# A change to a kernel

A Trainium2 kernel in Tile. Each change is traced through the code before it is run; then its result is given, and at the end why.

## The inputs

From the reference program:

~~~python
kernel_name = 'mk_adaln_attn_ffn_d2_seqx_r4_9a46e1'
~~~

The reference program's inputs, by name, type and shape:

~~~text
x: float32 [8, 512, 256]
cond_512: float32 [8, 128]
itok_BxS_0_999: int32 [8, 512]
itok_BxS_0_4: int32 [8, 512]
cond_64: float32 [8, 64]
fside_Bx32_0: float32 [8, 32]
mask_BxS_ik0: int32 [8, 512]
L0_cond_k_aff_w: float32 [256, 128]
L0_cond_k_aff_b: float32 [256]
L0_cond_k_w: float32 [256, 256]
L0_cond_k_b: float32 [256]
L0_cond_o_aff_w: float32 [256, 128]
L0_cond_o_aff_b: float32 [256]
L0_cond_o_w: float32 [256, 256]
L0_cond_o_b: float32 [256]
L0_attn_w_qkv: float32 [768, 256]
L0_attn_b_qkv: float32 [768]
L0_attn_w1_write: float32 [64, 256]
L0_attn_w2_write: float32 [64, 256]
L0_attn_w1_read: float32 [64, 256]
L0_attn_w2_read: float32 [64, 256]
L0_attn_w_out: float32 [256, 256]
L0_attn_b_out: float32 [256]
L0_attn_decay_logits: float32 [16]
L0_attn_bias_scale: float32 [16]
L0_cond2_pw_g: float32 [250, 256]
L0_cond2_pw_b: float32 [250, 256]
L0_cond2_cp_g: float32 [5, 256]
L0_cond2_cp_b: float32 [5, 256]
L0_cond2_tm_g: float32 [5, 256]
L0_cond2_tm_b: float32 [5, 256]
L0_cond2_ms_g: float32 [3, 256]
L0_cond2_ms_b: float32 [3, 256]
L0_cond2_mem_W1: float32 [128, 256]
L0_cond2_mem_b1: float32 [256]
L0_cond2_mem_W2: float32 [256, 256]
L0_cond2_mem_b2: float32 [256]
L0_cond2_mem_g: float32 [256]
L0_cond2_mem_be: float32 [256]
L0_cond2_noi_W1: float32 [64, 256]
L0_cond2_noi_b1: float32 [256]
L0_cond2_noi_W2: float32 [256, 256]
L0_cond2_noi_b2: float32 [256]
L0_cond2_noi_g: float32 [256]
L0_cond2_noi_be: float32 [256]
L0_cond2_res_W1: float32 [32, 256]
L0_cond2_res_b1: float32 [256]
L0_cond2_res_W2: float32 [256, 256]
L0_cond2_res_b2: float32 [256]
L0_cond2_res_g: float32 [256]
L0_cond2_res_be: float32 [256]
L0_cond2_int_W1: float32 [1536, 256]
L0_cond2_int_b1: float32 [256]
L0_cond2_int_W2: float32 [256, 256]
L0_cond2_int_b2: float32 [256]
L0_cond2_int_g: float32 [256]
L0_cond2_int_be: float32 [256]
L0_cond2_aw: float32 [6]
L0_ffn_Wr: float32 [256, 8]
L0_ffn_br: float32 [8]
L0_ffn_W1: float32 [8, 256, 1024]
L0_ffn_b1: float32 [8, 1024]
L0_ffn_W2: float32 [8, 1024, 256]
L0_ffn_b2: float32 [8, 256]
L1_cond_down_project: float32 [256, 64]
L1_cond_down_gamma: float32 [128, 64]
L1_cond_down_beta: float32 [128, 64]
L1_cond_up_project: float32 [64, 256]
L1_cond_up_gamma: float32 [128, 256]
L1_cond_up_beta: float32 [128, 256]
L1_attn_Wq: float32 [256, 256]
L1_attn_bq: float32 [256]
L1_attn_Wk: float32 [256, 256]
L1_attn_bk: float32 [256]
L1_attn_Wv: float32 [256, 256]
L1_attn_bv: float32 [256]
L1_attn_Wo: float32 [256, 256]
L1_attn_bo: float32 [256]
L1_attn_orf: float32 [64, 16]
L1_cond2_W_dec: float32 [128, 7710]
L1_cond2_b_dec: float32 [7710]
L1_cond2_V: float32 [30, 256]
L1_ffn_weight_q: int8 [256, 256]
L1_ffn_weight_scale: float32 [256]
L1_ffn_bias: float32 [256]
~~~

## The kernel

This version passes the check below. Parts that the changes do not touch are left out, as marked.

~~~python
import itertools
from contextlib import ExitStack
import numpy as np
import concourse.bass as bass
import concourse.tile as tile
from concourse import mybir
from concourse._compat import with_exitstack
from concourse.masks import make_identity
F32 = mybir.dt.float32
BF16 = mybir.dt.bfloat16
I32 = mybir.dt.int32
I8 = mybir.dt.int8
# ... lines 13 to 15 left out
P = 128
NB = 8
S = 512
NT = 4
D = 256
H = 16
# ... lines 22 to 25 left out
CAP = 80
# ... lines 27 to 29 left out
def rev6(t):
    n = t.shape[1]
    return bass.AP(t.tensor, t.offset + 5, [list(t.ap[0]), [6, n], [-1, 6]])
@with_exitstack
def tile_kernel(ctx: ExitStack, tc: tile.TileContext, t, out):
    nc = tc.nc
    glob = ctx.enter_context(tc.tile_pool(name="glob", bufs=1))
    dram = ctx.enter_context(tc.tile_pool(name="dram", bufs=1, space=bass.MemoryType.DRAM))
    def pool(ctx, name, bufs=1, side="left", space=None):
        kw = {} if space is None else dict(space=space)
        return ctx.enter_context(tc.tile_pool(name=name, bufs=bufs, side=side, reuse_waits="tile", **kw))
    PSUM = bass.MemoryType.PSUM
    pinned = [None]
    def pin(ins):
        if pinned[0] is not None:
            tc.add_manual_dep(ins.ins, pinned[0].ins.name,
                              mybir.DependencyInfo(mybir.DependencyClass.NoSync,
# ... lines 47 to 52 stand in the diff
        pin(nc.tensor.transpose(*a))
    ident = glob.tile([P, P], F32, tag="ident", name="ident")
    make_identity(nc, ident)
    sT = glob.tile([P, NB], F32, tag="sT", name="sT")
    nc.sync.dma_start(out=sT, in_=t["sT"])
# ... lines 58 to 61 left out
    def load(pool, name, shape, view=None, dt=F32):
        w = pool.tile(shape, dt, tag="w_" + name, name="w_" + name)
        nc.sync.dma_start(out=w, in_=t[name] if view is None else view)
        return w
# ... lines 66 to 73 left out
    def layernorm_stats(wk, xs, n=P):
# ... lines 75 to 81 left out
        nc.scalar.activation(rs[:n, :m], mv[:n, :m, 1], AF.Sqrt, bias=eps5[:n])
        nc.vector.reciprocal(rs[:n, :m], rs[:n, :m])
        return [(mv[:n, i, 0:1], rs[:n, i:i + 1]) for i in range(m)]
    def stage_a1(ctx):
        cp = pool(ctx, "a1c")
        wk = pool(ctx, "a1w", 2)
        xp = pool(ctx, "a1x", 1, "right")
# ... lines 89 to 98 left out
        kaff = load(xp, "ck_affT", [P, D])
        kaffb = load(xp, "ck_affb", [P, 2])
        kwT = load(xp, "ck_wT", [P, 2, D], rows(t["ck_wT"], 2))
        kb = load(xp, "ck_b", [P, 2])
        xT0 = load_xT(0)
        oaff = load(xp, "co_affT", [P, D])
        oaffb = load(xp, "co_affb", [P, 2])
        owT = load(xp, "co_wT", [P, 2, D], rows(t["co_wT"], 2))
        ob = load(xp, "co_b", [P, 2])
        dlp = load(xp, "dlp", [P, 4])
        bsp = load(xp, "bsp", [P, 4])
        dl = bc(cp, "dl", H)
        eps8 = cp.tile([P, 1], F32, tag="eps8", name="eps8")
        nc.vector.memset(eps8, 1e-8)
        def style(nm, aff, affb, wT):
# ... lines 114 to 132 stand in the diff
            yield dm
        style_k, style_o = style("k", kaff, kaffb, kwT), style("o", oaff, oaffb, owT)
        st_k = next(style_k)
        def scaled(b, tag, w, st):
            o = xp.tile([P, 2, D], F32, tag=tag, bufs=1, name=f"{tag}{b}")
            for c in range(2):
                (nc.vector if b < 2 else nc.gpsimd).tensor_scalar(o[:, c], w[:, c], st[:, c, b:b + 1], None, ALU.mult)
# ... lines 140 to 147 stand in the diff
        raw = xp.tile([P, H, 64], F32, tag="raw", name="raw")
        nc.vector.tensor_copy(raw.rearrange("p h n -> p (h n)"), eq[:, 16:17].to_broadcast([P, H * 64]))
        rawv = raw.rearrange("p h (g t) -> p g h t", t=4)
        e5 = xp.tile([P, 2], F32, tag="e5", name="e5")
        nc.vector.tensor_reduce(e5[:, 0:1], eq[:, 0:4], AX.X, ALU.add)
        nc.vector.tensor_reduce(e5[:, 1:2], eq[:, 8:8 + NSL], AX.X, ALU.add)
        othL = xp.tile([P, 32, 4], BF16, tag="othL", name="othL")
        othR = xp.tile([P, P, 4], BF16, tag="othR", name="othR")
        nc.vector.tensor_scalar(othL, eq[:, 0:4].unsqueeze(1).to_broadcast([P, 32, 4]), e5[:, 0:1], 1e30,
                                ALU.subtract, ALU.mult)
        nc.vector.tensor_copy(othR, eq[:, 0:4].unsqueeze(1).to_broadcast([P, P, 4]))
# ... lines 159 to 163 left out
        pick = xp.tile([P, NSL, 64], BF16, tag="pick", name="pick")
        nc.vector.tensor_tensor(pick, othRf.rearrange("p (s q) -> p s q", q=64),
                                eq[:, 8:8 + NSL].unsqueeze(2).to_broadcast([P, NSL, 64]), ALU.add)
# ... lines 167 to 171 left out
        g16 = [slice(32 * j, 32 * j + 16) for j in range(NT)]
        g32 = [slice(32 * j, 32 * j + 32) for j in range(NT)]
        h64 = [slice(64 * a, 64 * a + 64) for a in range(2)]
        ys = []
        for i in range(2):
            y = xp.tile([P, 2, 1 + S], F32, tag=f"y{i}", name=f"y{i}")
            nc.vector.memset(y[:, :, 0:1], 0.0)
            ys.append(y)
        class Cond:
            def __init__(self, b):
                self.b = b
                self.T, self.Tb, self.Vt, self.C, self.E = {}, {}, {}, {}, {}
            def load(self):
                b = self.b
                self.xT = load_xT(b) if b else xT0
                self.wm = scaled(b, "wm", kwT, st_k) if b else wm0
            def keys(self, oc):
                b = self.b
                if oc == 0:
                    self.kxF = xp.tile([P, 2, S], F32, tag="big", bufs=2, name=f"kxF{b}")
                ps = mm("kx_ps")
                for c in range(2):
                    pmm(ps, self.wm[:, c, oc * P:(oc + 1) * P], self.xT[:, c], start=c == 0, stop=c == 1)
                nc.scalar.activation(self.kxF[:, oc], ps, AF.Identity, bias=kb[:, oc:oc + 1], scale=dmk[:, oc, b:b + 1])
                if oc == 1:
                    kxd = dr.tile([D, S], F32, tag="kxd", name=f"kxd{b}")
                    ond = self.ond = dr.tile([D, S], F32, tag="ond", name=f"ond{b}")
                    nc.sync.dma_start(out=rows(kxd, 2), in_=self.kxF)
                    self.kxv = kxd.rearrange("(h d) s -> d h s", d=DH)
                    self.onv = ond.rearrange("(h d) s -> d h s", d=DH)
            def raws(self, u):
                for j in range(NT):
                    lo = j * P + u * 64
                    nc.sync.dma_start(out=raw[g16[j]], in_=self.kxv[:, :, lo:lo + 64])
            def spread(self, u):
                T = self.T[u] = xp.tile([P, 2 * NSL, 64], F32, tag="T", bufs=2, name="T")
                Tb = self.Tb[u] = xp.tile([P, 2 * NSL, 64], BF16, tag="Tb", bufs=1, name="Tb")
                nc.scalar.copy(T.rearrange("p g (h t) -> p g h t", t=4), rawv)
                nc.gpsimd.tensor_copy(Tb, T)
            def turned(self, u):
                T = self.T[u]
                Vt = self.Vt[u] = xp.tile([P, NSL, P], F32, tag="Vt", bufs=2, name="Vt")
                for half in range(2):
                    ps = mm("Vt_ps")
                    for i in range(4):
                        ptr(ps[:, i * P:(i + 1) * P], T[:, (half * 4 + i) * 2:(half * 4 + i) * 2 + 2].rearrange("p g r -> p (g r)"), ident)
                    nc.scalar.copy(Vt[:, half * 4:half * 4 + 4].rearrange("p s e -> p (s e)"), ps)
            def gram(self, ps, M):
                for sl in range(NSL):
                    for a in range(2):
                        for j in range(NT):
                            m = M[g16[j], 2 * sl + a]
                            pmm(ps[j][h64[a], sl * 64:(sl + 1) * 64], m, m, start=False, stop=sl == NSL - 1)
            def largest(self, u):
                mx = xp.tile([P, NT, NSL], F32, tag="kmx", bufs=2, name="kmx")
                ps = [ps_qk.tile([P, S], F32, tag="qk", name="ks_b") for j in range(NT)]
                for j in range(NT):
                    pmm(ps[j], othLf[g32[j]], othRf[g32[j]], start=True, stop=False)
                self.gram(ps, self.Tb[u])
                for j in range(NT):
                    nc.vector.tensor_reduce(mx[:, j], ps[j].rearrange("p (s q) -> p s q", q=64), AX.X, ALU.max)
                nc.vector.tensor_scalar(nmk[:, :, 8:8 + NSL], mx, -1.0, None, ALU.mult)
            def shift(self, u):
                pst = ps_mm.tile([P, S], BF16, tag="mm", name="nmk_t")[:, :P]
                ptr(pst, nmk.rearrange("p j e -> p (j e)"), identb)
                MT = xp.tile([P, P], BF16, tag="MT", bufs=2, name="MT")
                nc.scalar.copy(MT, pst)
                C = self.C[u] = []
                for a in range(2):
                    c = xp.tile([P, NSL, 64], BF16, tag=f"C{a}", bufs=1, name=f"C{a}")
                    nc.gpsimd.tensor_tensor(c, pick, MT[:, h64[a]].unsqueeze(1).to_broadcast([P, NSL, 64]), ALU.mult)
                    C.append(c.rearrange("p s q -> p (s q)"))
            def weights(self, u):
                ps = [ps_qk.tile([P, S], F32, tag="qk", name="ks_f") for j in range(NT)]
                for a in range(2):
                    for j in range(NT):
                        pmm(ps[j][h64[a]], bothf[g32[j]], self.C[u][a][g32[j]], start=True, stop=False)
                self.gram(ps, self.T[u])
                for j in range(NT):
                    self.E[j] = xp.tile([P, S], F32, tag="kE", bufs=4, name="kE")
                    self.latest = nc.scalar.activation(self.E[j], ps[j], AF.Exp, scale=DH ** -0.5)
            def out(self, u, a):
                if a == 0:
                    self.on = xp.tile([P, H * 64], F32, tag="on", bufs=1, name="on").rearrange("p (h n) -> p h n", h=H)
                on, Vt, E = self.on, self.Vt[u], self.E
                ps = mm("ko_ps")
                for sl in range(NSL):
                    for j in range(NT):
                        pmm(ps[g32[j], sl * 64:(sl + 1) * 64], Vt[h64[a], sl, g32[j]],
# ... lines 261 to 266 stand in the diff
                nc.vector.tensor_tensor(zv[:, :, 0:DH], zv[:, :, 0:DH],
                                        rz.unsqueeze(2).to_broadcast([P, 16, DH]), ALU.mult)
                z2 = xp.tile([P, S], F32, tag="z2", bufs=1, name="z2")
                nc.vector.transpose(z2, z)
                nc.gpsimd.tensor_copy(on.rearrange("p h (s a t) -> p s a h t", a=2, t=4)[:, :, a],
                                      z2.rearrange("p (s h t) -> p s h t", s=NSL, t=4))
                if a == 1:
                    for j in range(NT):
                        lo = j * P + u * 64
                        nc.sync.dma_start(out=self.onv[:, :, lo:lo + 64], in_=on[g16[j]])
            def back(self):
# ... lines 278 to 280 left out
                self.wo = scaled(b, "wo", owT, st_o)
            def result(self, oc):
                b = self.b
                ps = mm("y_ps")
                for c in range(2):
                    pmm(ps, self.wo[:, c, oc * P:(oc + 1) * P], self.oT[:, c], start=c == 0, stop=c == 1)
                nc.vector.tensor_scalar(ys[b % 2][:, oc, 1:1 + S], ps, dmo[:, oc, b:b + 1],
                                        ob[:, oc:oc + 1], ALU.mult, ALU.add)
        conds = {}
        def cond(b):
            if b not in conds:
                conds[b] = Cond(b)
            return conds[b]
        c0, c1 = cond(0), cond(1)
        c0.load()
# ... lines 296 to 301 stand in the diff
        wB = load(xp, "wvl", [P, 2, 512], rows(t["wvl"], 2))
        bv = bc(cp, "bv", D)
        wqp = load(xp, "wqp", [P, 2, 512], rows(t["wqp"], 2))
        wkp = load(xp, "wkp", [P, 2, 512], rows(t["wkp"], 2))
        bqp = load(xp, "bqp", [P, 4])
        bkp = load(xp, "bkp", [P, 4])
        bout = bc(cp, "bout", D)
        wout = load(cp, "wout", [P, 2, D], rows(t["wout"], 2))
        for i, nm in enumerate(("pid", "cid", "mid")):
            nc.sync.dma_start(out=ids[:, i], in_=t[nm])
# ... lines 312 to 314 left out
        def ln_sigmoid(name, l, n):
            o = cp.tile([P, n], F32, tag=name, name=name)
            sp = wk.tile([P, H], F32, tag="sp", name="sp")[:, :n]
            nc.scalar.activation(sp, l, AF.Abs)
            nc.scalar.activation(sp, sp, AF.Exp, scale=-1.0)
# ... lines 320 to 323 left out
        def by_row(name, spans):
            m = wk.tile([P, 4, 32], F32, tag="byrow", name="byrow")
            nc.vector.memset(m, 0.0)
            for lo, hi, v in spans:
                nc.vector.memset(m[:, :, lo:hi], v)
# ... lines 329 to 339 left out
        far = cp.tile([P, 4], F32, tag="far", name="far")
        wt = cp.tile([P, H, P], F32, tag="wt", name="wt")
        ramps = xp.tile([P, NT * 2 * H, 6], F32, tag="L", name="ramps", bufs=1).rearrange("p n e -> p (n e)")
# ... lines 343 to 351 left out
        def decays():
# ... lines 353 to 367 left out
            yield
        lines = []
        for i in range(2):
            sl = xp.tile([P, NT, 4, 32], F32, tag=f"ln{i}", name=f"ln{i}")
            nc.gpsimd.memset(sl, 0.0)
            lines.append(sl)
        vones = []
        for i in range(2):
            v1 = cp.tile([P, NT, H, 32], F32, tag=f"v1_{i}", name=f"v1_{i}")
            nc.gpsimd.memset(v1, 0.0)
            nc.gpsimd.memset(v1[:, :, :, 16:17], 1.0)
            vones.append(v1)
        above = cp.tile([P, NT * P], BF16, tag="above", name="above")
# ... lines 381 to 387 left out
        for i in range(2):
            nm = cp.tile([P, NT, 4, 32], BF16, tag=f"nm{i}", name=f"nm{i}")
            nc.gpsimd.memset(nm, 0.0)
            nmaxs.append(nm)
        maxs = []
        for i in range(2):
            mx = cp.tile([P, 4, 16], F32, tag=f"mx{i}", name=f"mx{i}")
            nc.gpsimd.memset(mx, -3e38)
            maxs.append(mx)
        def points(b):
            y = ys[b % 2]
            v1 = vones[b % 2]
            pts = xp.tile([P, 2, NT * 2 * H, 4], F32, tag="big", bufs=2, name="pts")
            for j in range(NT):
                lo = 1 + j * P
                psb = mm("vl_ps")
                for c in range(2):
                    pmm(psb[:, :448], y[:, c, lo:lo + P], wB[:, c, :448], start=c == 0, stop=c == 1)
                for c in range(2):
                    pmm(psb[:, 448:], y[:, c, lo - 1:lo - 1 + P], wB[:, c, 448:], start=c == 0, stop=c == 1)
# ... lines 408 to 410 left out
                nc.scalar.copy(pts[:, :, j * 2 * H:(j + 1) * 2 * H],
                               psb[:, D:].rearrange("p (a h d) -> p a h d", a=2, d=4))
                if j < NT - 1:
                    yield
# ... lines 415 to 421 stand in the diff
                else:
                    eng.tensor_tensor(o[:, :, 3:5], u[:, :, 1:2].to_broadcast([P, NL, 2]), v[:, :, 2:4], ALU.mult)
# ... lines 424 to 438 stand in the diff
            yield
# ... lines 440 to 456 stand in the diff
                for j in range(NT):
                    pmm(ps[:, j * P:(j + 1) * P], sl[:, j].rearrange("p h e -> p (h e)"), ident,
                        start=False, stop=j == NT - 1)
                if q:
                    nc.scalar.activation(qt0, ps, AF.Identity, bias=bqp[:, g:g + 1], scale=sq[:, g:g + 1])
                    for dst, src, n in ((0, 1, 2), (3, 3, 1)):
                        nc.gpsimd.tensor_tensor(
# ... lines 464 to 477 stand in the diff
                self.q = wk.tile([P, S], BF16, tag="qb", name="qb", bufs=1)
                self.k = wk.tile([P, S], BF16, tag="kb", name="kb", bufs=1)
                nc.scalar.copy(self.q, qt0)
                nc.scalar.copy(self.k, kts)
                self.mx = maxs[hg % 2]
                self.nm = nmaxs[hg % 2]
            def first(self, gs):
                q, k, mx = self.q, self.k, self.mx
                r16 = {g: slice(32 * g, 32 * g + 16) for g in gs}
                tl = lambda j: slice(j * P, (j + 1) * P)
                bank = lambda nm: {g: ps_qk.tile([P, S], F32, tag="qk", name=nm) for g in gs}
                d = bank("mx_d")
                for g in gs:
                    pmm(d[g], identb, above, start=True, stop=False)
                for j in range(NT):
                    for g in gs:
                        pmm(d[g][:, tl(j)], q[r16[g], tl(j)], k[r16[g], tl(j)], start=False, stop=j == 3)
                for g in gs:
                    nc.vector.tensor_reduce(mx[:, g, 0:4], d[g].rearrange("p (j k) -> p j k", k=P), AX.X, ALU.max)
                o = bank("mx_o")
                for g in gs:
                    pmm(o[g][:, 0:3 * P], q[r16[g], tl(3)], k[r16[g], 0:3 * P], start=True, stop=True)
                for g in gs:
                    nc.vector.tensor_reduce(mx[:, g, 7:8], o[g][:, :3 * P], AX.X, ALU.max)
            def second(self, gs):
                q, k, mx = self.q, self.k, self.mx
                r16 = {g: slice(32 * g, 32 * g + 16) for g in gs}
                tl = lambda j: slice(j * P, (j + 1) * P)
                o = {g: ps_qk.tile([P, S], F32, tag="qk", name="mx_m") for g in gs}
                for g in gs:
                    pmm(o[g][:, 0:P], q[r16[g], tl(1)], k[r16[g], 0:P], start=True, stop=False)
                for g in gs:
                    pmm(o[g][:, P:3 * P], q[r16[g], tl(2)], k[r16[g], 0:2 * P], start=False, stop=True)
                for g in gs:
                    nc.vector.tensor_reduce(mx[:, g, 5:14:4],
                                            o[g][:, :3 * P].rearrange("p (j k) -> p j k", k=P), AX.X, ALU.max)
            def done(self):
                nm, mx = self.nm, self.mx
                nc.vector.tensor_tensor(mx[:, :, 6], mx[:, :, 9], mx[:, :, 13], ALU.max)
# ... lines 517 to 522 stand in the diff
                mt = wk.tile([P, S], BF16, tag="mt", name="mt")
                nc.scalar.copy(mt, ps)
                return mt
        r32 = [slice(32 * g, 32 * g + 32) for g in range(4)]
        r16 = [slice(32 * g, 32 * g + 16) for g in range(4)]
        tl = lambda k: slice(k * P, (k + 1) * P)
# ... lines 529 to 533 left out
        class Heads:
            def __init__(self, b, hg, tabs, AO, mt):
                self.b, self.hg, self.tabs, self.AO, self.mt = b, hg, tabs, AO, mt
                self.d, self.o, self.ed, self.eo = {}, {}, {}, {}
            def incidence(self, gs):
                qt0, qts, ktc, kts, kt1 = self.tabs
                for g in gs:
                    self.d[g] = ps_sd.tile([P, S], F32, tag="sd", name="sd")
                return [[((self.d[g][:, tl(k)], ktc[r32[g], tl(k)], qt0[r32[g], tl(k)]),
                          dict(start=k == 0, stop=k == 3)) for g in gs] for k in range(NT)]
            def decay(self, gs):
                for g in gs:
                    d3 = self.d[g].rearrange("p (k q) -> p k q", q=P)
                    nc.vector.tensor_tensor(d3, d3, wt[:, self.hg * 4 + g].unsqueeze(1).to_broadcast([P, NT, P]),
                                            ALU.mult)
            def scores(self, gs):
                qt0, qts, ktc, kts, kt1 = self.tabs
                kw = dict(skip_group_check=True, start=False)
                return [[((self.d[g], onesb[r32[g]], self.mt[r32[g]]), dict(stop=False, **kw)) for g in gs]] + \
                    [[((self.d[g][:, tl(k)], kts[r16[g], tl(k)], qt0[r16[g], tl(k)]), dict(stop=k == 3, **kw))
                      for g in gs] for k in range(NT)]
            def weights(self, gs):
                for g in gs:
                    e = self.ed[g] = wk.tile([P, NT, P], F32, tag="ed", name="ed", bufs=6)
                    nc.scalar.activation(e.rearrange("p k q -> p (k q)"), self.d.pop(g), AF.Exp)
                    zeroed.append(nc.gpsimd.affine_select(
                        e, e, pattern=[[0, NT], [1, P]], compare_op=ALU.is_ge, fill=0.0, base=0,
                        channel_multiplier=-1))
            def left(self, gs, part):
                qt0, qts, ktc, kts, kt1 = self.tabs
                mt = self.mt
                o = self.o = {g: ps_qk.tile([P, S], F32, tag="qk", name=f"o{part}") for g in gs}
                if part == 0:
                    return [
                        [((o[g][:, 0:3 * P], onesb[r32[g]], mt[r32[g], P:]), dict(start=True, stop=False)) for g in gs],
                        [((o[g][:, 0:P], kts[r32[g], 0:P], qts[r32[g], 0:P]), dict(start=False, stop=False)) for g in gs],
                        [((o[g][:, P:3 * P], kt1[r32[g], :], qts[r32[g], P:3 * P]), dict(start=False, stop=True)) for g in gs]]
                return [
                    [((o[g][:, 0:2 * P], onesb[r32[g]], mt[r32[g], 2 * P:]), dict(start=True, stop=False)) for g in gs],
                    [((o[g][:, 2 * P:3 * P], onesb[r32[g]], mt[r32[g], 3 * P:]), dict(start=False, stop=False)) for g in gs],
                    [((o[g][:, 0:2 * P], kts[r32[g], P:2 * P], qts[r32[g], P:3 * P]), dict(start=False, stop=False)) for g in gs],
                    [((o[g][:, 2 * P:3 * P], kts[r32[g], 2 * P:3 * P], qts[r32[g], 3 * P:]), dict(start=False, stop=True)) for g in gs]]
            def left_weights(self, gs, part):
                for g in gs:
                    e = self.eo[g, part] = wk.tile([P, 3 * P], F32, tag="eo", name="eo", bufs=10)
                    nc.scalar.activation(e, self.o[g][:, :3 * P], AF.Exp)
            def values(self):
                v1 = vones[self.b % 2]
                av = ps_qk.tile([P, S], F32, tag="qk", name="av")
                ed, eo = self.ed, self.eo
                for k, lo, hi, src, first, last in (
# ... lines 585 to 591 left out
                    for g in range(4):
                        pmm(av[r32[g], lo * P:hi * P], v1[:, k, self.hg * 4 + g], src(g), start=first, stop=last)
                self.avs = wk.tile([P, S], F32, tag="avs", name="avs", bufs=1)
                nc.vector.tensor_copy(self.avs, av)
            def gather(self):
# ... lines 597 to 602 left out
                nc.vector.reciprocal(rd, pv4[:, :, :, 16])
                nc.vector.tensor_tensor(
                    AO[:, :, hg * 64:(hg + 1) * 64].rearrange("p j (g d) -> p j g d", g=4),
                    pv4[:, :, :, 0:DH], rd.unsqueeze(3).to_broadcast([P, NT, 4, DH]), ALU.mult)
        def residual(b):
# ... lines 608 to 614 stand in the diff
            for c in range(2):
                ps = mm("ao_t")
                for j in range(NT):
                    ptr(ps[:, j * P:(j + 1) * P], AO[:, j, c * P:(c + 1) * P], ident)
                nc.scalar.copy(aT[:, c], ps)
            yield
            for j in range(NT):
# ... lines 622 to 624 left out
                nc.vector.tensor_tensor(xr[:, j], xr[:, j], ps[:, :D], ALU.add)
                if j == 1:
                    yield
            stored.append(nc.sync.dma_start(out=rows(x1d[b], NT), in_=xr))
            yield
        def states():
# ... lines 631 to 634 left out
            cols = lambda lo, k: small[:, lo:lo + k * NB].rearrange("p (k b) -> p k b", b=NB)
            sv, hid, hex_, vT = cols(0, 3), cols(64, 6), cols(128, 6), cols(192, 6)
            w1 = xp.tile([P, 4, D], F32, tag="Vt", name="mw1", bufs=2)
            vec = [raw.rearrange("p h n -> p (h n)")[:NB].rearrange("p (i f) -> p i f", f=D),
                   xp.tile([P, 4, D], F32, tag="on", bufs=1, name="mvec")[:NB],
                   xp.tile([P, 4, D], F32, tag="T", bufs=2, name="mvec")[:NB]]
# ... lines 641 to 644 left out
            w2 = []
            for u, (nm, k, src) in enumerate(zip(names, rows_in, ("sT", "c64T", "fsT"))):
                nc.sync.dma_start(out=sv[:k, u], in_=t[src])
                nc.sync.dma_start(out=w1[:k, u], in_=t[nm + "_W1"])
                w = xp.tile([P, 2, D], F32, tag="kE", bufs=4, name="mw2_" + nm)
                nc.sync.dma_start(out=w, in_=rows(t[nm + "_W2"], 2))
                w2.append(w)
                for i, q in enumerate(("_b2", "_g", "_be")):
                    nc.sync.dma_start(out=vec[u][:, i], in_=t[nm + q].partition_broadcast(NB))
            iwa = xp.tile([P, 4, D], F32, tag="T", bufs=2, name="iwa")
# ... lines 655 to 657 left out
            for _ in range(6):
                yield
# ... lines 660 to 668 left out
            nc.vector.tensor_tensor(hid, ps[:, :6 * NB].rearrange("p (q b) -> p q b", b=NB),
                                    b1.unsqueeze(2).to_broadcast([P, 6, NB]), ALU.add)
            nc.scalar.activation(hex_, hid, AF.Exp, scale=-1.0)
            yield
# ... lines 673 to 681 left out
            yield
            for us in ((0, 1), (2,)):
                ps = mm("mo_ps")
                for i, u in enumerate(us):
                    for c in range(2):
                        pmm(ps[:NB, i * D:(i + 1) * D], hid[:, 2 * u + c], w2[u][:, c], start=c == 0, stop=c == 1)
                for i, u in enumerate(us):
                    nc.vector.tensor_tensor(vec[u][:, 0], vec[u][:, 0], ps[:NB, i * D:(i + 1) * D], ALU.add)
            yield
# ... lines 691 to 695 left out
            yield
            yield
# ... lines 698 to 701 left out
            yield
# ... lines 703 to 709 left out
            yield
        A, B = (0, 1), (2, 3)
        units, tabs = {}, {}
        steps = [(b, g) for b in range(NB) for g in range(4)]
        def take(gen, n=1):
            for _ in range(n):
                next(gen, None)
# ... lines 717 to 764 stand in the diff
        def places(b, g):
            n = cond(b + 2) if b + 2 < NB else None
            m = cond(b + 3) if b + 3 < NB else None
            y = cond(b + 1) if b + 1 < NB else None
            out = [[] for _ in range(9)]
            def put(k, of, *calls):
                if of is not None:
                    out[k].extend(calls)
            of_n = lambda name, *a: (lambda: getattr(n, name)(*a))
            of_m = lambda name, *a: (lambda: getattr(m, name)(*a))
            of_y = lambda name, *a: (lambda: getattr(y, name)(*a))
            pt = lambda: take(point)
            fin = lambda: take(end)
            st = lambda: take(state)
            if g == 0:
                put(0, y, of_y("back"))
                put(3, y, of_y("result", 0))
                put(4, y, of_y("result", 1))
                put(5, y, pt)
                put(6, n, of_n("spread", 0), of_n("raws", 1))
                put(8, y, pt)
            elif g == 1:
# ... lines 787 to 815 stand in the diff
            return out
        for i, (b, g) in enumerate(steps):
            if g == 0:
# ... lines 819 to 828 stand in the diff
                    call()
            together(h.incidence(A), last.left(B, 0) if last else ())
            h.decay(A)
# ... lines 832 to 846 stand in the diff
            if last:
                last.values()
# ... lines 849 to 863 stand in the diff
                if last.hg == 3:
# ... lines 865 to 870 stand in the diff
            last.left_weights(B, part)
        last.values()
        last.gather()
# ... lines 874 to 879 stand in the diff
    xres = glob.tile([P, NTILE, D], F32, tag="xres", name="xres")
    def load_x(b):
        nc.sync.dma_start(out=xres[:, b * NT:(b + 1) * NT], in_=rows(x1d[b], NT))
    gates = glob.tile([P, 2, NTILE], F32, tag="gates", name="gates")
    yrow = glob.tile([P, 2, NTILE], I32, tag="yrow", name="yrow")
# ... lines 885 to 892 left out
    def stage_a2(ctx):
# ... lines 894 to 896 left out
        wk = pool(ctx, "a2w", 2)
# ... lines 898 to 904 left out
        def gather(u):
            got[u] = [[gp.tile([P, w, D], F32, tag=f"g{k}", name=f"g{k}_{n}") for k, w in enumerate((2, 6))]
                      for n in (2 * u, 2 * u + 1)]
            for k, nm in enumerate(("tab_pw", "tab_cm")):
                for i in U2:
                    n = 2 * u + i
                    yield nc.gpsimd.indirect_dma_start(
                        got[u][i][k].rearrange("p w d -> p (w d)"), None, t[nm],
                        bass.IndirectOffsetOnAxis(ap=ids[:, k, n:n + 1], axis=0))
        load_x(0)
        for ins, after in zip(itertools.chain(gather(0), gather(1)), zeroed[-9:-1]):
            tc.add_manual_dep(ins.ins, after.ins.name,
                              mybir.DependencyInfo(mybir.DependencyClass.NoSync, mybir.DependencyReason.DATA),
                              reason="order of gathers")
# ... lines 919 to 921 left out
        for o, lo, hi in ((wx[:, 0:2], 4, 6), (wy, 6, 10), (wx[:, 2:4], 10, 12), (wx[:, 4:8], 0, 4)):
            nc.sync.dma_start(out=o, in_=iw[:, lo:hi])
        load_x(1)
        iw2 = load(cp, "int_W2", [P, 2, D], rows(t["int_W2"], 2))
# ... lines 926 to 949 left out
        slot = cp.tile([P, NS], F32, tag="slot", name="slot")
        nc.gpsimd.iota(slot, pattern=[[1, NS]], base=1, channel_multiplier=0,
                       allow_small_or_imprecise_dtypes=True)
# ... lines 953 to 1005 left out
        def choose(b):
            G = [P, NT, NE]
            ts = slice(b * NT, (b + 1) * NT)
            l = lg[:, ts]
            new = lambda nm, shape: wk.tile(shape, F32, tag="r_" + nm, name="r_" + nm)
# ... lines 1011 to 1023 left out
            M = new("M", G)
            nc.vector.tensor_tensor(M, oh[:, 0], oh[:, 1], ALU.add)
            sels[b] = oh, e, M
        def places(b):
            oh, e, M = sels[b]
# ... lines 1029 to 1036 left out
            new = lambda nm, shape: wk.tile(shape, F32, tag="r_" + nm, name="r_" + nm)
# ... lines 1038 to 1063 left out
        def normalize(us, rs, nm, gathers=None):
# ... lines 1065 to 1078 left out
        def negated_means(mv, rs, n):
            nm = up.tile([P, 4], F32, tag="nmr", name="nmr")
# ... lines 1081 to 1104 left out
        for it in range(1, NU + 7):
# ... lines 1106 to 1124 left out
            lo, hi = (0 if u is not None else 2), (4 if y is not None else 2)
# ... lines 1126 to 1162 left out
        G = [P, NTILE, NE]
# ... lines 1164 to 1208 left out
    def stage_b(ctx):
        wp = pool(ctx, "bwt", 1, "right")
        hp = pool(ctx, "bh")
        wk = pool(ctx, "bw", 2)
# ... lines 1213 to 1216 left out
        def experts_weights(e):
# ... lines 1218 to 1220 left out
            w2 = wp.tile([P, 8, D], F32, tag=f"w2_{i}", name=f"w2_{e}")
# ... lines 1222 to 1226 left out
        for e in range(NE):
            w1, w2 = nxt
# ... lines 1229 to 1245 left out
            for r0 in range(0, NR, P):
# ... lines 1247 to 1255 left out
                for b in range(r0 // CAP, (r0 + n - 1) // CAP + 1):
                    lo, hi = max(r0, b * CAP), min(r0 + n, (b + 1) * CAP)
# ... lines 1258 to 1274 left out
    def stage_c(ctx):
        cp = pool(ctx, "cc")
        wk = pool(ctx, "cw", 2)
# ... lines 1278 to 1308 left out
        for i in range(2):
# ... lines 1310 to 1312 left out
            vts.append(cp.tile([P, NT, D], F32, tag=f"cv{i}", name=f"cv{i}"))
# ... lines 1314 to 1326 left out
        class Front:
# ... lines 1328 to 1364 left out
                u = wk.tile([P, 2, S], F32, tag=nm + "T", name=nm + "T")
# ... lines 1366 to 1427 left out
            def keyvalues_turned(self):
# ... lines 1429 to 1432 left out
                pt = ps.rearrange("p (u e) -> p u e", e=32)
# ... lines 1434 to 1442 left out
                at = self.at = wk.tile([P, 2, S], F32, tag="at", name="at")
# ... lines 1444 to 1458 left out
            def out(self, js):
                for j in js:
                    n = self.b * NT + j
                    ps = small("wo_ps")
                    for c in range(2):
                        pmm(ps[:, :D], self.at[:, c, j * P:(j + 1) * P], wo[:, c], start=c == 0, stop=c == 1)
                    nc.vector.tensor_tensor(xres[:, n], xres[:, n], ps[:, :D], ALU.add)
# ... lines 1466 to 1658 left out
~~~

## The check

Each version is built for the chip and then run in the instruction-level simulator with its race detector on. The run must end, and the outputs must be finite and agree with the reference within bounds. A version can fail by a data race, a semaphore race, a deadlock, NaN or inf, wrong values, a read of memory that it has not written, or a refusal by the build. The simulator fills memory that was never written with NaN and refuses most reads of bytes that still belong to an earlier tile. Tile gives a tile its slot at its first write; tiles of one tag take their slots in the order in which the code first writes them, while other ready work may be reordered; a deadlock over slots is found when the kernel is built.

## Change 1, to the kernel above

~~~diff
--- before.py
+++ after.py
@@ -47,6 +47,19 @@
                                                    mybir.DependencyReason.DATA),
                               reason="order of products")
         pinned[0] = ins
+    def traced():
+        return len(nc.cur_bb.bb.instructions)
+    def in_order(start):
+        last = {}
+        for i in nc.cur_bb.bb.instructions[start:]:
+            if i.engine not in (mybir.EngineType.DVE, mybir.EngineType.Activation, mybir.EngineType.Pool):
+                continue
+            if i.engine in last:
+                tc.add_manual_dep(i, last[i.engine].name,
+                                  mybir.DependencyInfo(mybir.DependencyClass.NoSync,
+                                                       mybir.DependencyReason.DATA),
+                                  reason="order as traced")
+            last[i.engine] = i
     def pmm(*a, **kw):
         pin(nc.tensor.matmul(*a, **kw))
     def ptr(*a):
@@ -114,19 +127,19 @@
             st = xp.tile([P, 2, NB], F32, tag="st_" + nm, name="st_" + nm)
             ps = mm("st_ps")
             for c in range(2):
-                nc.tensor.matmul(ps[:, c * NB:(c + 1) * NB], aff[:, c * P:(c + 1) * P], sT, start=True, stop=True)
+                pmm(ps[:, c * NB:(c + 1) * NB], aff[:, c * P:(c + 1) * P], sT, start=True, stop=True)
             for c in range(2):
                 nc.vector.tensor_scalar(st[:, c], ps[:, c * NB:(c + 1) * NB], affb[:, c:c + 1], None, ALU.add)
             yield st
             st2 = xp.tile([P, 2, NB], F32, tag="st2_" + nm, name="st2_" + nm)
             nc.vector.tensor_tensor(st2, st, st, ALU.mult)
-            w2 = xp.tile([P, 2, D], F32, tag="w2", bufs=2, name="w2_" + nm)
+            w2 = xp.tile([P, 2, D], F32, tag="kE", bufs=4, name="w2_" + nm)
             nc.gpsimd.tensor_tensor(w2, wT, wT, ALU.mult)
             dm = xp.tile([P, 2, NB], F32, tag="dm_" + nm, name="dm_" + nm)
             ps = mm("dm_ps")
             for oc in range(2):
                 for c in range(2):
-                    nc.tensor.matmul(ps[:, oc * NB:(oc + 1) * NB], w2[:, c, oc * P:(oc + 1) * P], st2[:, c],
+                    pmm(ps[:, oc * NB:(oc + 1) * NB], w2[:, c, oc * P:(oc + 1) * P], st2[:, c],
                                      start=c == 0, stop=c == 1)
             nc.scalar.activation(dm.rearrange("p c b -> p (c b)"), ps[:, :2 * NB], AF.Sqrt, bias=eps8)
             nc.vector.reciprocal(dm, dm)
@@ -140,8 +153,6 @@
             return o
         wm0 = scaled(0, "wm", kwT, st_k)
         dmk = next(style_k)
-        st_o = next(style_o)
-        dmo = next(style_o)
         NU, NSL = 2, 8
         eq = xp.tile([P, 32], F32, tag="eq", name="eq")
         nc.vector.tensor_reduce(eq, ident.rearrange("p (j x) -> p x j", x=32), AX.X, ALU.add)
@@ -261,6 +272,9 @@
                             E[j][h64[a], sl * 64:(sl + 1) * 64], start=sl == 0, stop=sl == NSL - 1)
                 z = xp.tile([P, S], F32, tag="z", bufs=1, name="z")
                 nc.vector.transpose(z, ps)
+                self.z = z
+            def divided(self, u, a):
+                z, on = self.z, self.on
                 zv = z.rearrange("p (n x) -> p n x", x=32)
                 rz = xp.tile([P, 16], F32, tag="rz", bufs=2, name="rz")
                 nc.vector.reciprocal(rz, zv[:, :, 16])
@@ -296,6 +310,8 @@
         c0.keys(0)
         c0.keys(1)
         c0.raws(0)
+        st_o = next(style_o)
+        dmo = next(style_o)
         c1.load()
         c1.keys(0)
         c1.keys(1)
@@ -415,7 +431,9 @@
             p2, p1 = pts[:, 0], pts[:, 1]
             NL = NT * 2 * H
             L = xp.tile([P, NL, 6], F32, tag="L", name="L", bufs=1)
-            M = xp.tile([P, H * 64], F32, tag="on", name="M", bufs=1)[:, :NL * 6].rearrange("p (n e) -> p n e", e=6)
+            M = (xp.tile([P, H * 64], F32, tag="on", name="M", bufs=1) if b else
+                 xp.tile([P, 2 * NSL, 64], F32, tag="T", name="M", bufs=2).rearrange("p g r -> p (g r)"))
+            M = M[:, :NL * 6].rearrange("p (n e) -> p n e", e=6)
             def products(eng, o, u, v, part):
                 if part == 0:
                     eng.tensor_tensor(o[:, :, 0:3], u[:, :, 0:1].to_broadcast([P, NL, 3]), v[:, :, 1:4], ALU.mult)
@@ -424,15 +442,15 @@
                     eng.tensor_tensor(o[:, :, 5:6], u[:, :, 2:3], v[:, :, 3:4], ALU.mult)
             for o, u, v in ((L, p1, p2), (M, p2, p1)):
                 for part in range(2):
-                    products(nc.gpsimd, o, u, v, part)
-                yield
+                    products(nc.vector if o is M and not b else nc.gpsimd, o, u, v, part)
+            yield
             nc.vector.tensor_tensor(L, L, M, ALU.subtract)
             nc.gpsimd.tensor_tensor(M, L, L, ALU.mult)
             yield
             nrm = xp.tile([P, NL], F32, tag="nrm", name="nrm", bufs=1)
             nc.vector.tensor_reduce(nrm, M, AX.X, ALU.add)
+            nc.scalar.activation(nrm, nrm, AF.Sqrt)
             yield
-            nc.scalar.activation(nrm, nrm, AF.Sqrt)
             nc.vector.tensor_scalar(nrm, nrm, 1e-12, None, ALU.max)
             nc.vector.reciprocal(nrm, nrm)
             units[b] = L.rearrange("p (t h) e -> p t h e", t=NT), nrm.rearrange("p (t h) -> p t h", t=NT)
@@ -440,17 +458,19 @@
         def tables(b, g):
             y = ys[b % 2]
             L, nrm = units[b]
-            new = lambda nm, n=S: wk.tile([P, n], F32, tag=nm, name=nm, bufs=3)
+            new = lambda nm, n=S: wk.tile([P, n], F32, tag=nm, name=nm, bufs=4 if nm in ("qts", "kts") else 3)
+            gs = slice(g * P, (g + 1) * P)
+            for sl, lo in ((lines[0], g * 4), (lines[1], H + g * 4)):
+                hs = slice(lo, lo + 4)
+                for j in range(NT):
+                    l6 = L[:, j, hs]
+                    nc.gpsimd.tensor_tensor(sl[:, j, :, 16:22], l6 if lo < H else rev6(l6),
+                                            nrm[:, j, hs].unsqueeze(2).to_broadcast([P, 4, 6]), ALU.mult)
+            yield
             qt0, qts, ktc, kts, kt1 = tabs[b, g] = \
                 new("qt0"), new("qts"), new("ktc"), new("kts"), new("kt1", P)
-            gs = slice(g * P, (g + 1) * P)
             for w, q in ((wqp, True), (wkp, False)):
                 sl = lines[0 if q else 1]
-                hs = slice((0 if q else H) + g * 4, (0 if q else H) + g * 4 + 4)
-                for j in range(NT):
-                    l6 = L[:, j, hs]
-                    nc.gpsimd.tensor_tensor(sl[:, j, :, 16:22], l6 if q else rev6(l6),
-                                            nrm[:, j, hs].unsqueeze(2).to_broadcast([P, 4, 6]), ALU.mult)
                 ps = mm("qt_ps" if q else "kt_ps")
                 for c in range(2):
                     pmm(ps, w[:, c, gs], y[:, c, 1:1 + S], start=c == 0, stop=False)
@@ -464,14 +484,15 @@
                             qts[:, dst * P:(dst + n) * P].rearrange("p (j q) -> p j q", q=P),
                             qt0[:, src * P:(src + n) * P].rearrange("p (j q) -> p j q", q=P),
                             fq[:, g].unsqueeze(1).to_broadcast([P, n, P]), ALU.mult)
-                    nc.scalar.activation(qts[:, 2 * P:3 * P], qts[:, 3 * P:], AF.Copy, scale=far[:, g:g + 1])
                 else:
                     nc.vector.scalar_tensor_tensor(
                         kts.rearrange("p (j k) -> p j k", k=P), ps.rearrange("p (j k) -> p j k", k=P),
                         bkp[:, g:g + 1], fk[:, g].unsqueeze(1).to_broadcast([P, NT, P]), ALU.add, ALU.mult)
                     nc.scalar.activation(ktc, ps, AF.Copy, scale=isline)
-                    nc.scalar.activation(kt1, kts[:, 0:P], AF.Copy, scale=far[:, g:g + 1])
                 yield
+            nc.scalar.activation(qts[:, 2 * P:3 * P], qts[:, 3 * P:], AF.Copy, scale=far[:, g:g + 1])
+            nc.scalar.activation(kt1, kts[:, 0:P], AF.Copy, scale=far[:, g:g + 1])
+            yield
         class RowShift:
             def __init__(self, hg, tabs):
                 qt0, kts = tabs[0], tabs[3]
@@ -517,6 +538,8 @@
                 nc.vector.tensor_tensor(mx[:, :, 0:4], mx[:, :, 0:4], mx[:, :, 4:8], ALU.max)
                 nc.vector.tensor_scalar(nm[:, :, :, 0], mx[:, :, 0:4].rearrange("p g j -> p j g"), -1.0, None,
                                         ALU.mult)
+            def turned(self):
+                nm = self.nm
                 ps = ps_mm.tile([P, S], BF16, tag="mm", name="nm_t")
                 for j in range(NT):
                     ptr(ps[:, j * P:(j + 1) * P], nm[:, j].rearrange("p g e -> p (g e)"), identb)
@@ -608,7 +631,7 @@
             xr = wk.tile([P, NT, D], F32, tag="xr", name=f"xr{b}", bufs=1)
             nc.sync.dma_start(out=xr, in_=rows(t["x"], NTILE)[:, b * NT:(b + 1) * NT])
             for j in range(NT):
-                tc.keep_in_program_order(nc.gpsimd.tensor_tensor(xr[:, j], xr[:, j], bout, ALU.add))
+                nc.gpsimd.tensor_tensor(xr[:, j], xr[:, j], bout, ALU.add)
             return xr
         def finish(b, AO, xr):
             aT = wk.tile([P, 2, S], F32, tag="aT", name="aT", bufs=1)
@@ -717,48 +740,61 @@
         order = [(c0, 0), (c0, 1), (c1, 0), (c1, 1)]
         decay = decays()
         point = points(0)
-        def front(k):
-            c, u = order[k]
-            c.spread(u)
-            if k + 1 < len(order):
-                order[k + 1][0].raws(order[k + 1][1])
-            c.largest(u)
-            c.turned(u)
-        front(0)
-        c0.shift(0)
+        begun = traced()
+        def spread(k):
+            if k < 4:
+                order[k][0].spread(order[k][1])
+                if k < 3:
+                    order[k + 1][0].raws(order[k + 1][1])
+        of = lambda k, name, *a: getattr(order[k][0], name)(order[k][1], *a) if k < 4 else None
+        spread(0)
+        of(0, "largest")
+        of(0, "turned")
+        spread(1)
+        of(0, "shift")
+        of(1, "largest")
         for k in range(3):
-            c, u = order[k]
-            front(k + 1)
-            c.weights(u)
-            with tc.issue_after(c.latest.ins):
-                take(decay)
-            order[k + 1][0].shift(order[k + 1][1])
-            c.out(u, 0)
-            c.out(u, 1)
+            of(k, "weights")
+            spread(k + 2)
+            of(k + 1, "shift")
+            of(k + 1, "turned")
+            of(k, "out", 0)
+            of(k, "divided", 0)
+            of(k + 2, "largest")
+            of(k, "out", 1)
+            of(k, "divided", 1)
+            take(decay)
             if k == 1:
                 c0.back()
-        c1.weights(1)
         for oc in range(2):
             c0.result(oc)
-        take(point, 2)
-        c1.out(1, 0)
+        take(point, 4)
+        cond(2).load()
+        of(3, "weights")
         take(point)
-        c1.out(1, 1)
+        for oc in range(2):
+            cond(2).keys(oc)
+        cond(2).raws(0)
         take(point)
-        cond(2).load()
-        cond(2).keys(0)
-        cond(2).keys(1)
-        cond(2).raws(0)
+        for a in range(2):
+            of(3, "out", a)
+            of(3, "divided", a)
         take(point, 99)
-        take(tables(*steps[0]), 99)
+        table = tables(*steps[0])
+        take(table, 4)
         state = states()
         shift = RowShift(0, tabs[steps[0]])
         table = tables(*steps[1])
+        take(table)
         for gs in (A, B):
             shift.first(gs)
             shift.second(gs)
             take(table)
-        mt = shift.done()
+        shift.done()
+        mt = shift.turned()
+        take(table)
+        table = tables(*steps[2])
+        take(table)
         none = iter(())
         last = done = None
         point = end = none
@@ -787,29 +823,30 @@
                 put(2, y, pt)
                 put(3, y, pt)
                 out[4].append(fin)
-                put(4, y, pt)
                 out[5].append(fin)
                 put(5, y, pt)
                 put(6, y, pt)
                 put(7, n, of_n("largest", 0))
-                out[8].append(fin)
+                put(8, n, of_n("turned", 0))
                 put(8, y, pt)
             elif g == 2:
                 put(0, n, of_n("shift", 0))
                 put(1, n, of_n("weights", 0))
-                put(2, n, of_n("turned", 0), of_n("spread", 1))
+                put(2, m, of_m("load"), of_m("keys", 0))
+                put(3, n, of_n("spread", 1))
                 put(4, n, of_n("out", 0, 0))
-                put(5, n, of_n("out", 0, 1))
-                put(6, m, of_m("load"))
+                put(5, n, of_n("divided", 0, 0), of_n("turned", 1))
+                put(6, n, of_n("out", 0, 1))
                 put(7, n, of_n("largest", 1))
-                put(8, m, of_m("keys", 0))
+                put(8, n, of_n("divided", 0, 1))
+                out[8].append(fin)
             else:
                 put(0, n, of_n("shift", 1))
-                put(1, n, of_n("weights", 1))
-                put(2, n, of_n("turned", 1))
+                put(1, m, of_m("keys", 1), of_m("raws", 0))
+                put(2, n, of_n("weights", 1))
                 put(4, n, of_n("out", 1, 0))
-                put(5, n, of_n("out", 1, 1))
-                put(8, m, of_m("keys", 1), of_m("raws", 0))
+                put(5, n, of_n("divided", 1, 0))
+                put(6, n, of_n("out", 1, 1), of_n("divided", 1, 1))
             if n is None and (y is None or g > 1):
                 for k in (2, 3, 4, 5, 8):
                     out[k].append(st)
@@ -819,10 +856,6 @@
                 AO = wk.tile([P, NT, D], F32, tag="AO", name=f"AO{b}")
                 point = points(b + 1) if b + 1 < NB else none
             h = Heads(b, g, tabs.pop((b, g)), AO, mt)
-            if g == 3:
-                h.xr = residual(b)
-            table = tables(*steps[i + 2]) if i + 2 < len(steps) else none
-            shift = RowShift((g + 1) % 4, tabs[steps[i + 1]]) if i + 1 < len(steps) else None
             due = places(b, g)
             def place(k):
                 for call in due[k]:
@@ -832,15 +865,21 @@
             if last:
                 last.left_weights(B, 0)
             place(0)
-            take(table, 2)
+            take(table)
+            shift = RowShift((g + 1) % 4, tabs[steps[i + 1]]) if i + 1 < len(steps) else None
+            if g < 3:
+                take(table)
             place(1)
             place(2)
+            if g == 3:
+                take(table)
             if shift:
                 shift.first(A)
             together(h.scores(A), last.left(B, 1) if last else ())
             if last:
                 last.left_weights(B, 1)
             h.weights(A)
+            take(table)
             if shift:
                 shift.second(A)
             place(3)
@@ -849,15 +888,16 @@
             if shift:
                 shift.first(B)
             place(4)
-            if shift:
-                shift.second(B)
             together(h.incidence(B), h.left(A, 0))
             h.decay(B)
             h.left_weights(A, 0)
+            if shift:
+                shift.second(B)
+                shift.done()
             place(5)
-            mt = shift.done() if shift else None
             together(h.scores(B), h.left(A, 1))
             h.left_weights(A, 1)
+            mt = shift.turned() if shift else None
             h.weights(B)
             if last:
                 last.gather()
@@ -865,6 +905,10 @@
                     end = finish(last.b, last.AO, last.xr)
             for k in range(6, 9):
                 place(k)
+            if g == 3:
+                h.xr = residual(b)
+            table = tables(*steps[i + 3]) if i + 3 < len(steps) else none
+            take(table)
             last = h
         for part in range(2):
             together(last.left(B, part))
@@ -874,6 +918,7 @@
         take(end, 9)
         take(finish(last.b, last.AO, last.xr), 9)
         take(state, 99)
+        in_order(begun)
     with ExitStack() as sub:
         stage_a1(sub)
     glob = pool(ctx, "glob2", 1, "right")
~~~

### Trace

1. Hunks in diff order.
 - `traced`/`in_order`: NoSync edges chaining DVE, Activation and Pool instructions.
 - `style`: `pmm`; `w2` moves to tag `kE`, bufs=4.
 - `st_o`/`dmo` move behind `c0.raws(0)`.
 - `out` splits into `out`/`divided` through `self.z`.
 - `points`: for b=0, `M` takes tag `T` and DVE; one yield is lost; Sqrt moves up.
 - `tables`: both `lines` are written in a first stage, the `far` copies go in a last stage, and `qts`/`kts` get bufs=4.
 - `RowShift.done` splits off `turned`. `residual` loses `keep_in_program_order`.
 - The prologue is re-pipelined, `places` re-timed, and the main loop takes `steps[i + 3]`; `in_order(begun)` ends it.

2. `in_order`. All edges point from a later traced instruction to an earlier one of the same engine. `pin` does the same for PE. Such edges cannot form a cycle with data edges, which also point backwards. A cycle needs a slot whose previous tile is still used later in the trace. So it is enough that each tag's live count in trace order stays within its bufs; the next steps count them.

3. `kE`. `w2` is [P,2,256] = 512 fp32, the size of `kE` [P,512]. `w2_k` and `w2_o` are read by their `dm_ps` products before any `weights`. Each `weights(k)` writes 4 tiles, and `out(k,1)` is traced before `weights(k+1)`; `weights(3)` follows `out(2,1)`. Four slots suffice.

4. Late `st_o`, `dmo`. Readers are `scaled(b, "wo", owT, st_o)` in `back` and `dmo[:, oc, b:b + 1]` in `result`. The first `back` is at k==1, after the assignment; as closure variables both are bound by then.

5. Prologue, slots T0..T3. `spread(0)`, `spread(1)` fill both `T` slots. In k=0, `spread(2)` reuses T0 after `turned(0)` and `weights(0)`. In k=1, `spread(3)` reuses T1 after `turned(1)` (k=0) and `weights(1)`. `spread(4)` is stopped by `if k < 4`, as is `largest` at k+2=4 in `of`. `Tb` has one slot: `largest(1)` precedes `spread(2)`, and `largest(2)` at the end of k=0 precedes `spread(3)`. `Vt`: `turned(2)` in k=1 follows `out(0,1)`; `turned(3)` in k=2 follows `out(1,1)`. `C` has one slot: `weights(k)` always precedes `shift(k+1)`.

6. Is `nmk` overwritten before it is turned? The sequence is largest0, shift0, largest1, then shift1, largest2, shift2, largest3, shift3. Each `ptr(pst, nmk...)` comes before the next `tensor_scalar(nmk...)`. The `raw` tile is read by `spread(k)` before `raws(k+1)`, and `c1.keys(1)` has set `kxv` before order[2] needs it.

7. `M` for b=0. Size 16*64 = 1024 fp32, and `NL*6` = 128*6 = 768 fits. It is the fifth `T` tile, so it takes T2's slot; `turned(2)` and `weights(2)` are traced before. T3 stays live for `weights(3)` in the other slot. The next `T` tile, cond(2)'s spread at (0,0) place 6, takes T3's slot, finished by then. Both M products run on DVE, from SBUF. `L` takes over the slot of `ramps` after three `take(decay)`, the same number as before.

8. `out`/`divided`. `z` and `on` have one slot each. The order is out0, divided0, out1, divided1 in the prologue and in g=2 (places 4, 5, 6, 8) and g=3 (4, 5, 6, 6). `self.on` is set at a==0, first written by the copy in `divided`, and both halves are written before the DMA under a==1. `self.z` is set in `out`. All names in `divided` are bound.

9. `points` steps. Yields now: j=0, 1, 2, then j=3 with products, subtract, reduce with Sqrt, final: 7 steps. Takes: g=0 at places 5 and 8; g=1 at 2, 3, 5, 6, 8; total 7. `units[b+1]` is therefore bound at (b,1) place 8. The first use is `tables(*steps[i + 3])` at the end of step (b,1), after places 6 to 8. It arrives just in time. Prologue: take 4, 1, 1, 99, so `units[0]` exists before `tables(*steps[0])`.

10. Is `L` (one slot) replaced while still read? `L` of b+1 is first written at (b,1) place 3. The last reader of `L` of b is the first stage of `tables(b,3)`, run at the end of step (b,0). It is earlier. `M` in `on` for b>0 lives from g=1 place 3 to place 6; cond's `on` starts at g=2 place 5 and ends at g=3 place 6. No overlap.

11. `tables` takes: stages lines, q, k, far. Step i takes q, k and far of i+2, then lines of i+3. For g=3 the k stage comes after place 2; the count remains 3. The prologue finishes tables 0 and 1 and takes lines of 2, so i=0 continues correctly. Middle, i=14: `RowShift` uses tabs 15, finished in step 13. Last: i=28 creates table 31, step 29 finishes it, step 30 uses it in `RowShift`; later ones are `none`.

12. Slots of the tables. When q of i+2 is written, `last.left(B, 1)` of i-1 is still to come and reads `qts` and `kts`: i-1, i, i+1, i+2 make four, and bufs=4. `kt1` of i-1 is last read by `left(B, 0)`, traced before; `qt0` and `ktc` of i-1 ended in its own step. Three suffice. Space: two more 2 KiB tiles against two 2 KiB `w2` slots gone, net 0.

13. `lines` are rewritten at the end of step i, after the q and k products of i+2. `qb`/`kb` (one slot): the previous `second(B)` is in step i-1. `done` follows `second(B)`, and `turned` reads the `nm` it wrote.

14. Loop places. `Tb`: spread0 (g0,6), largest0 (g1,7), spread1 (g2,3), largest1 (g2,7). `Vt`: turned0 (g1,8), turned1 (g2,5), out0 (g2,4 and 6). `C`: shift0, weights0 at g2 0, 1; shift1 (g3,0), weights1 (g3,2). `raw`: spread1 reads it at (g2,3), cond(b+3) refills it at (g3,1) after its `keys(1)`. `big`: pts end at (g1,3), `kxF` starts at (g2,2). All fit.

15. `residual`, `xr` with one slot. `finish(b-1)` has 3 yields; takes at (g1,4), (g1,5), (g2,8) reach the store. `residual(b)` writes at the end of g=3, later, and `last.xr` is read in the next step. For b=7 `h.xr` is set before the final `finish`.

16. `states` starts at (6,2), after `points(7)` and cond(7) released `on`, `T`, `kE`, `Vt`. Takes: 5 per step over 6 steps.

17. Could the NoSync edges weaken a needed same-engine wait? The Trainium skill's VectorE page says DRAIN does not make a same-engine read-after-write safe, so the data semaphore must remain. `in_order` only adds an edge; nothing printed removes the traced dependency, and how the builder merges the two is unprinted.

18. Weighing. No printed line gives a live count above its bufs, an unbound name or a wrong index. The riskiest new access is the `L`/`units` hand-over, closed by `tables(*steps[i + 3])` standing after places 6 to 8; next is the fourth `qts`/`kts` slot, closed by `bufs=4 if nm in ("qts", "kts")`. What remains is unseen lines and the merging of edges. The forecast is that the version passes.

Verdict before the run: it passes the check (chance of passing: 77 in 100).

### Result

The version passed the check. It also gave the right result on a Trainium2 chip.

## Why change 1 passed

A near version deadlocked:

~~~text
DeadlockException: Deadlock detected!
Tile xr1_4906 (needed by I-4907, InstDMACopy from kernel.py::632) is waiting for a slot of tag 'xr' of pool 'a1w' (bufs=1); all of that tag's slots are held by xr0_3235.
Tile qts_1921 (needed by I-1933, InstTensorTensor from kernel.py::483) is waiting for a slot of tag 'qts' (without tag= or offset=, a tile's tag is its name) of pool 'a1w' (bufs=3); all of that tag's slots are held by qts_1536, qts_1602, qts_1692.
[cut]
~~~

From that version to this one:

~~~diff
--- before.py
+++ after.py
@@ -134,5 +134,5 @@
             st2 = xp.tile([P, 2, NB], F32, tag="st2_" + nm, name="st2_" + nm)
             nc.vector.tensor_tensor(st2, st, st, ALU.mult)
-            w2 = xp.tile([P, 2, D], F32, tag="w2", bufs=2, name="w2_" + nm)
+            w2 = xp.tile([P, 2, D], F32, tag="kE", bufs=4, name="w2_" + nm)
             nc.gpsimd.tensor_tensor(w2, wT, wT, ALU.mult)
             dm = xp.tile([P, 2, NB], F32, tag="dm_" + nm, name="dm_" + nm)
@@ -459,5 +459,5 @@
             y = ys[b % 2]
             L, nrm = units[b]
-            new = lambda nm, n=S: wk.tile([P, n], F32, tag=nm, name=nm, bufs=3)
+            new = lambda nm, n=S: wk.tile([P, n], F32, tag=nm, name=nm, bufs=4 if nm in ("qts", "kts") else 3)
             gs = slice(g * P, (g + 1) * P)
             for sl, lo in ((lines[0], g * 4), (lines[1], H + g * 4)):
~~~

The tight place is the slot count of `qts` and `kts`. In step i, `take(table)` after `place(0)` runs the q stage of table i+2. Only later does `together(h.scores(A), last.left(B, 1) if last else ())` read `kts` and `qts` of head i-1. Tables i-1, i, i+1 and i+2 are then live: four. The first such moment is i=1, with tables 0 to 3. `bufs=4 if nm in ("qts", "kts") else 3` gives each its slot.

The near version has `bufs=3` for all. Its message shows `qts_1921` waiting while `qts_1536`, `qts_1602` and `qts_1692` hold every slot: very likely table 3 against 0, 1 and 2. Table 0 is freed by products traced after the new write. The message does not print the edges that close the cycle. Likely `kts` shares in it: its DVE write would wait for the same products, while `in_order` chains behind it the reductions of `shift.first(A)`, whose `qk` banks those products may need. The wait of `xr1_4906` for `xr0_3235` comes much later in the trace and is likely a consequence; the slot count of `xr` is the same in the passing version.

The deciding rule, that live tiles in trace order must not exceed `bufs` where added same-engine edges keep the reads that would free a slot behind the new write, comes from the code and the message.

The trace in hindsight. The forecast was right. Step 12 decided it: it counted four live `qts` and `kts` tables, the fault of the near version, and closed it with `bufs=4`; its bound of three for `qt0`, `ktc` and `kt1` also recounts. Step 5 is false in "`largest(2)` at the end of k=0": it stands between `divided(0, 0)` and `out(0, 1)`, followed by `divided(0, 1)` and `take(decay)`. It still precedes `spread(3)`, so the conclusion holds. Seven takes in step 9 and, in step 11, three stages of table `i+2` per step followed by the first of `i+3` recount. Step 17 left open how added NoSync edges merge with data edges; the simulator pass shows no race there, and the chip separately gave the right result. Step 18 put the `L`/`units` hand-over above the slot count; the near version broke on the latter.

To carry over. When a table generator in a software pipeline is moved relative to the last reads of an older head, count the live tiles of each tag at the new first write, in trace order, against `bufs`, especially where added same-engine edges forbid the scheduler to reorder.
